# A change to a kernel

A Trainium2 kernel in raw Bass. Each change is traced through the code before it is run; then its result is given, and at the end why.

## The inputs

From the reference program:

~~~python
kernel_name = 'mk_gnn_ffn_d2_gnn_r16_5592f5'
~~~

The reference program's inputs, by name, type and shape:

~~~text
x: float32 [3125, 256]
src: int32 [103125]
dst: int32 [103125]
L0_gnn_W: float32 [4, 64, 256]
L0_gnn_att: float32 [4, 128]
L0_ffn_sW1: float32 [256, 256]
L0_ffn_sb1: float32 [256]
L0_ffn_sW2: float32 [256, 128]
L0_ffn_sb2: float32 [128]
L0_ffn_sW3: float32 [128, 256]
L0_ffn_sb3: float32 [256]
L0_ffn_eW1: float32 [4, 256, 128]
L0_ffn_eb1: float32 [4, 128]
L0_ffn_eW2: float32 [4, 128, 64]
L0_ffn_eb2: float32 [4, 64]
L0_ffn_eW3: float32 [4, 64, 256]
L0_ffn_eb3: float32 [4, 256]
L0_ffn_gW: float32 [256, 4]
L0_ffn_gb: float32 [4]
L1_gnn_W1: float32 [256, 256]
L1_gnn_b1: float32 [256]
L1_gnn_W2: float32 [256, 256]
L1_gnn_b2: float32 [256]
L1_gnn_a: float32 [1]
L1_ffn_attention_mask: float32 [8, 1, 1, 256]
L1_ffn_wr: float32 [256, 1]
L1_ffn_br: float32 [1]
L1_ffn_w1: float32 [256, 1024]
L1_ffn_b1: float32 [1024]
L1_ffn_w2: float32 [1024, 256]
L1_ffn_b2: float32 [256]
~~~

## The kernel

This version passes the check below. Parts that the changes do not touch are left out, as marked.

~~~python
import concourse.bass as bass
from concourse import mybir
from contextlib import ExitStack, contextmanager
import itertools
FP32 = mybir.dt.float32
BF16 = mybir.dt.bfloat16
FP32R = mybir.dt.float32r
I32 = mybir.dt.int32
ALU = mybir.AluOpType
ACT = mybir.ActivationFunctionType
AXX = mybir.AxisListType.X
N = 3125
P = 125
T = N // P
U = 5
F = 256
KF = F // 128
# ... lines 18 to 35 left out
QB = U * P
# ... lines 37 to 45 left out
SPLIT = ((0, 112), (112, P))
TOPK = N // 2 - 1
BITS = 4
NQ = 2 ** BITS
NR = 32 // BITS
# ... lines 51 to 56 stand in the diff
def scope(nc, k=None):
    with ExitStack() as ctx:
        own = ExitStack()
        sems = []
        def sb(name, shape, dt):
            return ctx.enter_context(nc.sbuf_tensor(name, shape, dt))
        def pb(name, shape, dt):
            return ctx.enter_context(nc.psum_tensor(name, shape, dt))
        def sem(name):
            sems.append(own.enter_context(nc.semaphore(name)))
            return sems[-1]
        yield sb, pb, sem
# ... lines 69 to 107 left out
def setup_phase(k):
    nc = k.nc
    with scope(nc) as (sb, pb, sem):
# ... lines 111 to 135 left out
def edges_and_projection_phase(k):
    nc = k.nc
    v, a, t_, g = nc.vector, nc.scalar, nc.tensor, nc.gpsimd
# ... lines 139 to 141 left out
    with scope(nc, k) as (sb, pb, sem):
        X = k.X
        zs = k.arena[:, :].bitcast(FP32).rearrange("p (t s) -> p t s", t=T)[:, :, 0:HEADS * D1]
        HT = sb("hT_batch", [128, 2, KF, QB], FP32)
# ... lines 146 to 160 left out
        wide = sb("es_wide", [P, HEADS], FP32)
# ... lines 162 to 203 left out
        pads_set, loaded, consts = sem("pads_set"), sem("loaded"), sem("consts")
# ... lines 205 to 457 left out
                def transposes(i):
                    for b, tiles in enumerate(BANKS):
                        if i:
                            pe.wait_ge(ht_ready, 3 * (i - 1) + b + 1)
                        pe.wait_ge(h_ready, U * i + tiles[-1] + 1)
                        for s, u in enumerate(tiles):
                            for q in range(KF):
                                last = t_.transpose(ps_t[:, b, (s * KF + q) * P:(s * KF + q + 1) * P],
                                                    X[:, i * U + u, q * 128:(q + 1) * 128], k.ident[0:P, 0:P])
                        last.then_inc(t_ready, 1)
# ... lines 468 to 530 left out
def copy_cut_act(a, cut, ps):
    for out, piece in cut_pieces(cut, ps):
        a.activation(out, piece, ACT.Copy)
HB = [(0, 1, 2), (3, 4)]
# ... lines 535 to 541 stand in the diff
def zrows(k):
    return k.arena[:, :].rearrange("p (t h e s) -> p t h e s", t=T, h=HEADS, e=2)
def count_phase(k):
    nc = k.nc
    v, a, t_ = nc.vector, nc.scalar, nc.tensor
    with scope(nc, k) as (sb, pb, sem):
        hots = U * U * 2 * P * 2
# ... lines 549 to 565 stand in the diff
            return zparts(k)[:, bass.ds(t, 1), :, :, c, :].rearrange("p a h e d -> p (a h) e d")
        with nc.Block() as block:
            @block.gpsimd
            def _(pool):
                clear_past(k, pool)
            @block.vector
            def _(dve):
                top_b = k.top[:, :].unsqueeze(1).to_broadcast([P, T, HEADS])
                v.tensor_tensor(out=src_exp[:, :, :, 0], in0=k.es[:, :, :], in1=top_b, op=ALU.subtract)
# ... lines 575 to 578 left out
                v.tensor_scalar(k.dst_exp[:, :, :, 1], u_dst[:, :, :], 0.01, None, ALU.mult)
                v.drain()
                v.tensor_tensor(out=m_dst[:, :, :], in0=u_dst[:, :, :], in1=k.dst_exp[:, :, :, 1], op=ALU.max)
                v.drain()
                v.tensor_tensor(out=k.dst_exp[:, :, :, 0], in0=u_dst[:, :, :], in1=m_dst[:, :, :], op=ALU.subtract)
# ... lines 584 to 616 left out
                with dve.Fori(1, T) as i:
# ... lines 618 to 620 left out
                dve.wait_ge(blk_done, U * T + U)
                for m in range(EARLY):
                    dve.wait_ge(k.mask_done, sum(GROUPS[m]))
                    upper_kinds(k, m)
                    v.drain()
                    lower_kinds(k, m).then_inc(k.kinds_done, GROUPS[m][1])
# ... lines 627 to 633 stand in the diff
                a.activation(src_exp[:, :, :, :], src_exp[:, :, :, :], ACT.Exp)
                a.activation(k.dst_exp[:, :, :, :], k.dst_exp[:, :, :, :], ACT.Exp)
                a.drain().then_inc(exps_done, 1)
                def hist_out(j, w, u):
                    act.wait_ge(hist_done, U * (U * j + w) + u + 1)
                    for b, groups in enumerate(HB):
                        n = len(groups) * G
                        last = a.activation(
# ... lines 642 to 653 stand in the diff
                def second_part(t):
                    act.wait_ge(rest_done, t + 1)
                    a.activation(zpart(t, 1), rest[:, :, :, :], ACT.Copy).then_inc(second_done, 1)
# ... lines 657 to 672 stand in the diff
                    act.wait_ge(blk_stored, 32 * (j + 1))
                    tile(j, 0)
                    with act.Fori(1, U if j < U - 1 else U - EARLY) as w:
                        tile(j, w)
                act.wait_ge(k.ed_first, 32)
                act.wait_ge(blk_stored, 32 * U + 32)
# ... lines 679 to 686 stand in the diff
                    pe.wait_ge(hot_done, U * i + u + 1)
                    pe.wait_ge(blk_done, U * i + u + 1 - BACK[u] + U)
                    for b, groups in enumerate(HB):
                        for s, gg in enumerate(groups):
                            for c in range(2):
                                last = t_.matmul(ps[0:P, PAIR[u], b, s * P:(s + 1) * P],
# ... lines 693 to 736 stand in the diff
                            sp.dma_start(k.counts[:, j * QB:(j + 1) * QB].rearrange("(t p) d -> p t d", p=P)[lo_:hi_],
                                         blk[j % 2][lo_:hi_, :, :]).then_inc(blk_stored, 16)
def more_windows_phase(k, r):
    nc = k.nc
    v, t_, g = nc.vector, nc.tensor, nc.gpsimd
    with scope(nc) as (sb, pb, sem):
# ... lines 743 to 746 left out
        win, rel, rq_i, rq_f = (k.kinds_mem[:, c * 2 * keys:(c + 1) * 2 * keys].bitcast(I32 if c == 2 else FP32).rearrange("p (u w) -> p u w", u=U)
# ... lines 748 to 781 left out
def store_last_block(k, sp):
    for lo_, hi_ in SPLIT:
        sp.dma_start(k.counts[:, (U - 1) * QB:N].rearrange("(t p) d -> p t d", p=P)[lo_:hi_],
                     k.blk[lo_:hi_, :, :]).then_inc(k.blk_stored, 16)
def clear_low_phase(k):
    nc = k.nc
    with scope(nc) as (sb, pb, sem):
        zero = k.kinds_mem[:, 0:N]
        zero_set, cleared = sem("zero_set"), sem("cleared")
        with nc.Block() as block:
# ... lines 792 to 795 left out
            @block.sync
# ... lines 797 to 803 stand in the diff
                with sp.Fori(0, T) as t:
                    sp.dma_start(k.counts_low[bass.ds(t * P, P), :], zero[:, :]).then_inc(cleared, 16)
                sp.wait_ge(cleared, 16 * T)
def more_counts_phase(k):
    nc = k.nc
    v, t_ = nc.vector, nc.tensor
    with scope(nc) as (sb, pb, sem):
        acc = k.kinds_mem[:, 0:2 * N].bitcast(FP32).rearrange("p (t c) -> p t c", t=T)
        high, low = (k.kinds_mem[:, (2 + c) * N:(3 + c) * N].rearrange("p (t c) -> p t c", t=T) for c in range(2))
        hots = U * P * 2
        row_hot, col_hot = (k.kinds_all[:, 4 * N + c * hots:4 * N + (c + 1) * hots].rearrange("p (u r c) -> p u r c", u=U, c=2) for c in range(2))
        ps = pb("m_ps", [128, 2, 512], FP32)
        in_done, hot_done, hist_done, sum_done, stored = sem("m_in"), sem("m_hot"), sem("m_hist"), sem("m_sum"), sem("m_stored")
        def tile(counts, i):
            return counts.rearrange("(t p) d -> p t d", p=P)[:, :, bass.ds(i * P, P)]
        with nc.Block() as block:
            @block.sync
            def _(sp):
                sp.sem_inc(stored, 32)
                with sp.Fori(0, T) as i:
                    sp.wait_ge(stored, 32 * (i + 1))
                    sp.dma_start(high[:, :, :], tile(k.counts, i)).then_inc(in_done, 16)
                    sp.dma_start(low[:, :, :], tile(k.counts_low, i)).then_inc(in_done, 16)
                    sp.wait_ge(sum_done, i + 1)
                    sp.dma_start(tile(k.counts, i), high[:, :, :]).then_inc(stored, 16)
                    sp.dma_start(tile(k.counts_low, i), low[:, :, :]).then_inc(stored, 16)
                sp.wait_ge(stored, 32 * (T + 1))
# ... lines 831 to 854 left out
            def _(pe):
                with pe.Fori(0, T) as i:
                    for u in range(U):
                        pe.wait_ge(hot_done, U * i + u + 1)
                        for b, groups in enumerate(HB):
                            for s, gg in enumerate(groups):
                                for c in range(2):
# ... lines 862 to 868 stand in the diff
        tile = k.kinds_mem[:, 0:N].rearrange("p (t c) -> p t c", t=T)
        tr, absent, junk = (k.kinds_mem[:, c * N:(c + 1) * N] for c in range(1, 4))
# ... lines 871 to 892 stand in the diff
                    pe.wait_ge(tile_in, 16 * (i + 1))
                    for t in range(T):
                        last = t_.matmul(ps[0:P, t // TQ, (t % TQ) * P:(t % TQ + 1) * P], tile[:, t, :], k.ident_bf[0:P, 0:P],
                                         start=True, stop=True)
                    last.then_inc(tr_psum, 1)
            @block.vector
            def _(dve):
                if with_max:
                    dve.wait_ge(es_loaded, 16 * HEADS)
                with dve.Fori(0, T) as i:
                    dve.wait_ge(tr_psum, i + 1)
# ... lines 904 to 918 left out
                    v.nop().then_inc(tr_done, 1)
# ... lines 920 to 923 left out
def gat_attend_phase(k, name, planes):
    nc = k.nc
    v, a, t_ = nc.vector, nc.scalar, nc.tensor
# ... lines 927 to 930 left out
    with scope(nc) as (sb, pb, sem):
        ec = k.es_mask
        has = sb(name + "has_edge", [P, T, HEADS], FP32)
# ... lines 934 to 950 left out
        act_passed = sem(name + "act_passed")
# ... lines 952 to 1107 left out
GROUPS = ((0, 4), (4, 4), (8, 4), (12, 4), (16, 4), (20, 5))
# ... lines 1109 to 1112 left out
    first = 4 * (m % RING)
# ... lines 1114 to 1140 left out
def gat_separable_phase(k):
    nc = k.nc
    v, a, t_ = nc.vector, nc.scalar, nc.tensor
    NM = len(GROUPS)
# ... lines 1145 to 1151 left out
    with scope(nc, k) as (sb, pb, sem):
# ... lines 1153 to 1157 left out
        num, den = k.num, k.den
# ... lines 1159 to 1163 left out
        cnt_in = [sem(f"cnt_in{m}") for m in range(NM)]
        ed_in = [sem(f"ed_in{h}") for h in range(HEADS)]
        mask_done, kinds_done, group_done = k.mask_done, k.kinds_done, sem("group_done")
        bank_done, slope_done, bank_free = sem("bank_done"), sem("slope_done"), sem("bank_free")
        act_passed = sem("act_passed")
        def data(b):
            return (b + U - 1) % U
        with nc.Block() as block:
# ... lines 1172 to 1175 left out
            def _(sp):
                sp.sem_inc(group_done, NM - 1)
                sp.sem_inc(bank_free, 2 * U)
# ... lines 1179 to 1183 left out
                def load_cnt(j, m):
                    t0, n = GROUPS[m]
                    for lo_, hi_ in SPLIT:
                        sp.dma_start(cnt[lo_:hi_, t0:t0 + n, :],
                                     k.counts.rearrange("(t p) d -> p t d", p=P)[lo_:hi_, t0:t0 + n, bass.ds(j * QB, QB)]).then_inc(cnt_in[m], 16)
                sp.wait_ge(mask_done, T)
                sp.wait_ge(k.blk_stored, 32 * U + 32)
                store_last_block(k, sp)
                sp.wait_ge(mask_done, 2 * T)
                for lo_, hi_ in SPLIT:
                    sp.dma_start(k.X[lo_:hi_, :, :], k.x.rearrange("(t p) f -> p t f", p=P)[lo_:hi_]).then_inc(x_in, 16)
                sp.wait_ge(k.blk_stored, 32 * U + 64)
                with sp.Fori(1, U) as b:
                    for h in range(HEADS - 1):
                        sp.wait_ge(mask_done, T * (HEADS * (b - 1) + h + 1))
                        load_ed(b - 1, h)
                    for m in range(NM):
                        if m == NM - 2:
                            sp.wait_ge(mask_done, T * HEADS * b)
                            load_ed(b - 1, HEADS - 1)
                        sp.wait_ge(kinds_done, T * (HEADS * b - 1) + sum(GROUPS[m]))
                        load_cnt(b - 1, m)
            @block.scalar
            def _(act):
                def scaled(b, h, some):
                    q = HEADS * b + h
                    for u in some:
                        pos = ORDER.index(u)
                        act.wait_ge(bank_free, U * q + U + pos + 1)
                        act.sem_inc(act_passed, 1)
                        act.wait_ge(bank_done, U * q + pos + 1)
                        act.sem_inc(act_passed, 1)
                        a.activation(slope[:, u, :], ps[0:P, BANK[h % 2][u], WP:WP + W3], ACT.Copy,
                                     scale=k.dst_exp[:, bass.ds(U * data(b) + u, 1), h, 1:2].rearrange("p a e -> p (a e)")).then_inc(slope_done, 1)
                def masks(b, h, m, part, first):
# ... lines 1219 to 1227 stand in the diff
                    if part[0] == 0 and m == RING - 1:
                        if not (first and h == 0):
                            act.wait_ge(bank_done, U * (HEADS * b + h))
                            act.sem_inc(act_passed, 1)
                    elif part[0] == 0:
                        act.wait_ge(group_done, (NM - 1) * (HEADS * b + h) + (m + RING + 1 if m < RING else m - RING + NM))
                        act.sem_inc(act_passed, 1)
                    for s in range(*part):
                        mask_tile(k, h, t0 + s, slots_of(m)[0] + s).then_inc(mask_done, 1)
                def block_masks(b, first):
                    for h in range(HEADS):
                        before = None if first and h == 0 else (b, h - 1) if h else (b - 1, HEADS - 1)
# ... lines 1240 to 1253 left out
            def _(dve):
                def make_kinds(b, h, m):
# ... lines 1256 to 1259 left out
                    dve.wait_ge(mask_done, T * q + t0 + n)
                    above = upper_kinds(k, m)
                    if m == WHOLE and h in WHOLE_HEADS:
                        above.then_inc(kinds_done, n)
                        return
                    v.drain()
                    lower_kinds(k, m).then_inc(kinds_done, n)
# ... lines 1267 to 1281 left out
                def block_kinds(b, first):
                    for h in range(HEADS):
                        before = None if first and h == 0 else (b, h - 1) if h else (b - 1, HEADS - 1)
# ... lines 1285 to 1345 left out
def moe_phase(k):
    nc = k.nc
    v, a, t_ = nc.vector, nc.scalar, nc.tensor
# ... lines 1349 to 1356 left out
    with scope(nc, k) as (sb, pb, sem):
        H = sb("h_moe", [P, U, F], FP32)
        HT = sb("hT_moe", [128, KF, QB], FP32)
# ... lines 1360 to 1419 left out
        with nc.Block() as block:
            @block.sync
            def _(sp):
# ... lines 1423 to 1438 left out
                    sp.dma_start(b3[r * E1:r * E1 + EX, :], wr["L0_ffn_eb3"]).then_inc(b3_in, 16)
                    sp.dma_start(b3[r * E1 + EX:(r + 1) * E1, :], wr["L0_ffn_sb3"].rearrange("(a f) -> a f", a=1)).then_inc(b3_in, 16)
# ... lines 1441 to 1447 stand in the diff
            @block.gpsimd
            def _(pool):
# ... lines 1450 to 1683 left out
            def _(pe):
                def transposes(i, first):
                    for b, tiles in enumerate(BANKS):
                        if not first and b == 0:
                            pe.wait_ge(share_out, 2 * PAIRS * i)
                        pe.wait_ge(h_ready, U * i + tiles[-1] + 1)
                        for s, u in enumerate(tiles):
                            for q in range(KF):
                                last = t_.transpose(ps_t[:, b, (s * KF + q) * P:(s * KF + q + 1) * P],
                                                    H[:, u, q * 128:(q + 1) * 128], k.ident[0:P, 0:P])
                        last.then_inc(t_ready, 1)
                def layers(i, first=False):
                    def free(m):
# ... lines 1697 to 1813 left out
SURE = TOPK - QB - (TOPK - QB) % P
SURE_T = T - U
NTS = SURE // P
# ... lines 1817 to 1820 left out
    def __init__(self, sb, sem, name, tiles, take, groups, memory=None):
        self.T, self.take, self.NT = tiles, take, groups
# ... lines 1823 to 1851 left out
        self.mask_done, self.mask_psum = sem(name + "mask_done"), sem(name + "mask_psum")
# ... lines 1853 to 1889 left out
def choice_places(dve, v, k, s, pos, ids, memory_free=lambda: None):
# ... lines 1891 to 1893 left out
    v.drain().then_inc(s.mask_done, 1)
# ... lines 1895 to 1930 left out
def choice_masks(pe, t_, k, s):
    pe.wait_ge(s.mask_done, 1)
# ... lines 1933 to 1935 left out
def choice_ids(pe, t_, s):
    for t in range(s.T):
        if t % 2 == 0 and t // 2 in s.parts:
            pe.wait_ge(s.hot_done, s.parts.index(t // 2) + 1)
# ... lines 1940 to 1946 stand in the diff
    NS = U * len(counts)
# ... lines 1948 to 1954 stand in the diff
    Q_LAST = 4 * U - 1
    COUNTS_AT = ((0, 13), (0, 17), (0, 20), (0, 24), (1, 4), (1, 9), (1, 14), (1, 19)) if len(counts) == 1 else ()
# ... lines 1957 to 1962 stand in the diff
        pa, ring, rstd, c_in = k.pa, k.ring, k.rstd, k.c_in
        pb_ = sb(name + "parts_b", [P, T, X2], FP32R)
        ROWS = [pa, pb_, pa, pb_]
        wide = sb(name + "wide", [P, RF, QB], FP32R)
        tmp = sb(name + "tmp", [P, U, F], FP32)
        spare_mem = sb(name + "meansT", [128, U * F], FP32)
        meansT = spare_mem[:, 0:KF * QB].rearrange("p (q c) -> p q c", q=KF)
# ... lines 1970 to 1974 left out
        resid_last = raw
# ... lines 1976 to 1985 stand in the diff
        slope = k.slope
        st = sb(name + "bn_st", [P, U, 6], FP32)
        mv = sb(name + "bn_mv", [P, U, 2], FP32)
        ps = pb(name + "ps", [128, U, 512], FP32)
        ps_w = pb(name + "ps_w", [128, 3, 512], FP32)
        s1.put_sums(ps_w[0:P, 0, 0:NR * NQ], ps_w[0:P, 2, 0:4 * SURE_T], ps_w[0:P, 1, 0:2 * NTS])
        b_in, w_in, next_in = sem(name + "b_in"), sem(name + "w_in"), sem(name + "next_in")
        wide_done, wide_used, sum_done, c_out = (sem(name + "wide_done"), sem(name + "wide_used"), sem(name + "sum_done"),
# ... lines 1994 to 2001 left out
        weights_done, x_stored = sem(name + "weights_done"), sem(name + "x_stored")
# ... lines 2003 to 2021 stand in the diff
                            counts_in(0, 0, s)
                    with sp.Fori(1 if n == 0 else 0, U if n < 3 else U - 2) as i:
                        for s in range(NS):
                            counts_in(n, i, s)
                for i in range(U - 2, U):
                    for part in range(len(LAST)):
                        for s in range(NS):
# ... lines 2029 to 2035 left out
            def _(pool):
# ... lines 2037 to 2057 left out
                for i in range(U - 1):
# ... lines 2059 to 2062 left out
                    pool.dma_start(rows_of_block(k.x_dram, i)[:, :, F:XR], k.stat[:, tiles, :]).then_inc(x_stored, 16)
# ... lines 2064 to 2067 left out
                pool.wait_ge(wide_done, TB * chunk_of(U, 0) + RB * U)
# ... lines 2069 to 2075 left out
            def _(pe):
                def sums_across(n, i, after):
                    rows = ROWS[n]
                    q = U * n + i
                    for s in range(NS):
# ... lines 2081 to 2083 left out
                        for some in turns:
                            for w in range(U):
# ... lines 2086 to 2088 left out
                                for c in some:
                                    c0, c1 = COLS[c]
# ... lines 2091 to 2169 left out
            def _(dve):
# ... lines 2171 to 2301 left out
                for n in range(3):
                    if n == 1:
                        dve.wait_ge(wide_done, TB * U + RB * U)
# ... lines 2305 to 2339 left out
                choice_places(dve, v, k, s1, k.early_pos, k.early_ids, lambda: dve.wait_ge(wide_done, TB * chunk_of(U, 0) + RB * U))
# ... lines 2341 to 2343 left out
            def _(act):
# ... lines 2345 to 2348 left out
                act.sem_inc(wide_done, RB * U)
                act.sem_inc(wide_used, RF)
                def hi(n, i):
                    act.wait_ge(top_done, U * (n + 1) + i + 1)
                    a.activation(ROWS[(n + 1) % 2][:, bass.ds(i * U, U), F:2 * F], tmp[:, :, :], ACT.Copy).then_inc(hi_done, 1)
                def widen(n, i, before):
                    q = U * n + i
                    for s in range(NS):
                        for w in range(U):
                            t = s * U + w
# ... lines 2359 to 2367 stand in the diff
                            else:
                                a.activation(wide[:, t % RF, :], tile, ACT.Copy).then_inc(wide_done, 1)
# ... lines 2370 to 2373 left out
                for n in range(3):
# ... lines 2375 to 2378 left out
                    with act.Fori(1, U) as i:
# ... lines 2380 to 2383 left out
                for i, root_at in ((U - 2, 4 * U), (U - 1, 3 * U)):
                    for part, some in enumerate(LAST):
                        c0, c1 = some[0] * P, (some[-1] + 1) * P
                        chunk = chunk_of(i, part)
                        for t in range(TB):
                            s = t // U
# ... lines 2390 to 2398 stand in the diff
    X, wr = k.X, k.args
    HB8 = HIDDEN // 128
    TAIL = TOPK - (NT - 1) * P
    GROUP = ((0, 3), (3, NTS - 3), (NTS, 3), (NTS + 3, NT - NTS - 3))
# ... lines 2403 to 2406 left out
    last = slice(L * U, T)
# ... lines 2408 to 2410 left out
    def banks(g):
# ... lines 2412 to 2414 left out
    with scope(nc) as (sb, pb, sem):
        H = sb("f_h", [P, NT, F], FP32)
        late = sb("f_rows_in", [P, NT - NTS, XR], FP32)
        HT = sb("f_hT", [128, 2, KF, QB], FP32)
# ... lines 2419 to 2421 left out
        A = sb("f_a", [128, HB8, QB], FP32)
# ... lines 2423 to 2435 left out
        s = Choice(sb, sem, "f_", T, TOPK - SURE, NT - NTS)
# ... lines 2437 to 2452 left out
        with nc.Block() as block:
            @block.sync
            def _(sp):
# ... lines 2456 to 2461 left out
                sp.dma_start(rows_of_block(k.x_dram, L)[:, :, F:XR], k.stat[:, last, :]).then_inc(x_stored, 16)
# ... lines 2463 to 2582 left out
            def _(act):
                a.activation(warm[:, :], k.eps[:, :], ACT.Gelu_apprx_tanh)
                def copies(g):
                    t0, n = GROUP[g]
                    for b, tiles in enumerate(banks(g)):
                        act.wait_ge(t_ready, sum(BANKN[0:g]) + b + 1)
                        for i, u in enumerate(tiles):
                            m = ROWS[t0 + u]
                            done = a.activation(HT[:, g % 2, :, u * P:u * P + m],
# ... lines 2592 to 2606 left out
            def _(pe):
                def transposes(g):
                    t0, n = GROUP[g]
                    for b, tiles in enumerate(banks(g)):
                        if g:
                            pe.wait_ge(ht_ready, sum(BANKN[0:g]))
                        for i, u in enumerate(tiles):
                            c = t0 + u
                            m = ROWS[c]
                            pe.wait_ge(h_ready, c + 1)
                            for q in range(KF):
                                done = t_.transpose(ps_t[:, b, (i * KF + q) * P:(i * KF + q) * P + m],
                                                    H[0:m, c, q * 128:(q + 1) * 128], k.ident[0:m, 0:m])
                        done.then_inc(t_ready, 1)
                def hidden(g, after={}):
                    pe.wait_ge(ht_ready, sum(BANKN[0:g + 1]))
                    n = cols(g)
                    for o in range(HB8):
# ... lines 2625 to 2627 left out
                        for q in range(KF):
                            done = t_.matmul(ps_f[:, m % 2, 0:n], w1[:, q, o * 128:(o + 1) * 128], HT[:, g % 2, q, 0:n],
                                             start=(q == 0), stop=(q == KF - 1))
                        done.then_inc(f_done, 1)
                        if o in after:
                            after[o]()
                def results(g, after={}):
                    t0, n = GROUP[g]
                    pe.wait_ge(f_out, HB8 * (g + 1))
                    for b, tiles in enumerate(banks(g)):
                        if g > 1:
                            pe.wait_ge(o_free, sum(BANKN[0:g - 2]) + min(b + 1, BANKN[g - 2]))
                        for i, u in enumerate(tiles):
                            m = ROWS[t0 + u]
                            for o in range(HB8):
                                done = t_.matmul(ps_o[0:m, g % 2, b, i * F:(i + 1) * F], A[:, o, u * P:u * P + m], w2[:, o, :],
                                                 start=(o == 0), stop=(o == HB8 - 1))
                                if u == tiles[-1] and o == HB8 - 1:
                                    done.then_inc(o_done, 1)
# ... lines 2647 to 2669 left out
def program(nc, **args):
# ... lines 2671 to 2673 left out
    (k.x, k.src, k.dst, k.L0_gnn_W, k.L0_gnn_att) = (args[n] for n in ("x", "src", "dst", "L0_gnn_W", "L0_gnn_att"))
    k.args = args
    k.out = args["out"]
    def dram(name, shape, dt):
        return nc.dram_tensor(name, shape, dt, kind="Internal").ap()
    k.z_dram = dram("z_dram", [T, P, HEADS, D1], FP32)
    k.es_dram = dram("es_dram", [T, HEADS, P], FP32)
    k.ed_dram = dram("ed_dram", [HEADS, T, P], FP32)
# ... lines 2682 to 2695 stand in the diff
        k.iota_row = sb("iota_row", [128, P], BF16)
        k.es = sb("es", [P, T, HEADS], FP32)
# ... lines 2698 to 2708 left out
        k.dst_exp = sb("dst_exp", [P, T, HEADS, 2], FP32)
        k.num_mem = sb("head_sums", [P, HEADS * U * D1], FP32)
        k.num = k.num_mem[:, :].rearrange("p (h u c) -> p h u c", h=HEADS, u=U)
# ... lines 2712 to 2714 left out
        with nc.sbuf_tensor("iota_mem", [128, GROUPS[2][1] * HEADS * WP], BF16) as k.iota_mem, nc.sbuf_tensor("arena", [P, ARENA], BF16) as k.arena:
# ... lines 2716 to 2719 left out
            with nc.sbuf_tensor("ed_rows", [P, HEADS, QB], FP32) as k.ed_b, nc.sbuf_tensor("blk", [P, T * QB + 1], BF16) as blk_mem, \
                    nc.sbuf_tensor("kinds_mem", [128, T * QB + 2 * N + 1], BF16) as k.kinds_all:
                k.kinds_mem = k.kinds_all[0:P]
                k.blk = blk_mem[:, 0:T * QB].rearrange("p (t d) -> p t d", t=T)
                count_phase(k)
                with nc.If_cmp(rounds.val, 2, "IS_GE"):
                    enter_branch(nc)
                    clear_past_phase(k)
                    clear_low_phase(k)
# ... lines 2729 to 2736 stand in the diff
                with nc.Else():
                    enter_branch(nc)
# ... lines 2739 to 2746 stand in the diff
        k.ffn_w1 = sb("ffn_w1", [128, KF, HIDDEN], FP32)
        k.ffn_b1 = sb("ffn_b1", [128, HIDDEN // 128], FP32)
        k.eps = sb("x_eps", [P, 1], FP32)
        k.slope = sb("x_slope", [P, 1], FP32)
# ... lines 2751 to 2758 stand in the diff
        k.wr_b = sb("router_w", [P, F], FP32)
        k.br_b = sb("router_b", [P, 1], FP32)
# ... lines 2761 to 2767 left out
        k.above_i = sb("above_i", [P, NQ - 1], I32)
# ... lines 2769 to 2778 stand in the diff
_INS = ['x', 'src', 'dst', 'L0_gnn_W', 'L0_gnn_att', 'L0_ffn_sW1', 'L0_ffn_sb1', 'L0_ffn_sW2', 'L0_ffn_sb2', 'L0_ffn_sW3',
        'L0_ffn_sb3', 'L0_ffn_eW1', 'L0_ffn_eb1', 'L0_ffn_eW2', 'L0_ffn_eb2', 'L0_ffn_eW3', 'L0_ffn_eb3', 'L0_ffn_gW',
# ... lines 2781 to 2797 left out
~~~

## The check

Each version is built for the chip and then run in the instruction-level simulator with its race detector on. The run must end, and the outputs must be finite and agree with the reference within bounds. A version can fail by a data race, a semaphore race, a deadlock, NaN or inf, wrong values, a read of memory that it has not written, or a refusal by the build. The simulator fills memory that was never written with NaN and refuses most reads of bytes that still belong to an earlier tile.

## Change 1, to the kernel above

~~~diff
--- before.py
+++ after.py
@@ -51,6 +51,10 @@
 XR = F + 4
 RB = 3
 CSPLIT = ((0, 112), (112, P))
+RP = 640
+CUT = 384
+COUNT_ROWS = (U - 1) * QB + RP
+COUNT_PITCH = 3136
 class Env:
     pass
 @contextmanager
@@ -535,7 +539,6 @@
 PAIR = [0, 1, 2, 0, 1]
 BACK = [2, 2, 5, 3, 3]
 TQ = 4
-TR_AFTER = [(0, 1), (2,), (3, 4), (5,), (6,)]
 NTB = (T + TQ - 1) // TQ
 def zparts(k):
     return zrows(k)[:, :, :, :, 0:W3].rearrange("p t h e (c d) -> p t h e c d", c=3)
@@ -549,17 +552,14 @@
         hot = k.x_mem[:, :, :].rearrange("p t f -> p (t f)").bitcast(BF16)[:, 0:hots].rearrange("p (u g e r c) -> p u g e r c", u=U, g=U, e=2, c=2)
         row_hot, col_hot = hot[:, :, :, 0, :, :], hot[:, :, :, 1, :, :]
         blk = [k.blk, k.kinds_mem[:, 0:T * QB].rearrange("p (t d) -> p t d", t=T)]
-        tr = k.kinds_mem[:, T * QB:T * QB + 2 * N].rearrange("p (a s) -> p a s", a=2)
         u_dst = sb("u_dst", [P, T, HEADS], FP32)
         m_dst = sb("m_dst", [P, T, HEADS], FP32)
         src_exp = sb("src_exp", [P, T, HEADS, 2], FP32)
         zs = k.arena[:, :].bitcast(FP32).rearrange("p (t s) -> p t s", t=T)[:, :, 0:HEADS * D1]
         full, rest = (k.num_mem[:, c * HEADS * 2 * D1:(c + 1) * HEADS * 2 * D1].rearrange("p (h e d) -> p h e d", h=HEADS, e=2) for c in range(2))
         ps = pb("ps_hist", [128, 3, 2, 512], FP32)
-        ps_tr = pb("ps_tr", [128, 2, 512], FP32)
         hot_done, hist_done, blk_done = sem("hot_done"), sem("hist_done"), sem("blk_done")
-        tr_psum, tr_done = sem("tr_psum"), sem("tr_done")
-        blk_stored, tr_stored = k.blk_stored, k.tr_stored
+        blk_stored = k.blk_stored
         terms_done, exps_done = sem("terms_done"), sem("exps_done")
         scaled, first_done, rest_done, second_done = sem("z_scaled"), sem("z_first"), sem("z_rest_done"), sem("z_second")
         def zpart(t, c):
@@ -627,7 +627,6 @@
                 v.drain()
             @block.scalar
             def _(act):
-                act.sem_inc(tr_done, 2)
                 act.sem_inc(blk_done, U)
                 act.sem_inc(first_done, 1)
                 act.wait_ge(terms_done, 1)
@@ -642,12 +641,6 @@
                             blk[j % 2][:, :, bass.ds(w * P + u * G * U + groups[0] * G, n)],
                             ps[0:P, PAIR[u], b, 0:n * T].rearrange("p (d t) -> p t d", t=T), ACT.Copy)
                     last.then_inc(blk_done, 1)
-                def tr_out(i, banks):
-                    for r in banks:
-                        n = min(TQ, T - r * TQ)
-                        act.wait_ge(tr_psum, NTB * i + r + 1)
-                        a.activation(tr[:, bass.ds(i % 2, 1), r * TQ * P:(r * TQ + n) * P].rearrange("p a c -> p (a c)"),
-                                     ps_tr[0:P, r % 2, 0:n * P], ACT.Copy).then_inc(tr_done, 1)
                 def first_part(t):
                     act.wait_ge(scaled, t + 1)
                     a.activation(zpart(t, 0), full[:, :, :, :], ACT.Copy).then_inc(first_done, 1)
@@ -657,16 +650,12 @@
                 def tile(j, w, early=None):
                     i = U * j + w
                     first = j == 0 and isinstance(w, int)
-                    if not first:
-                        act.wait_ge(tr_stored, 32 * i)
                     for u in range(U):
                         hist_out(j, w, u)
                         if u == 0 and not first:
                             second_part(i - 1)
                         if u == 1:
                             first_part(i)
-                        if not first:
-                            tr_out(i - 1, TR_AFTER[u])
                         if early is not None and u < GROUPS[early][1]:
                             mask_tile(k, 0, GROUPS[early][0] + u, slots_of(early)[0] + u).then_inc(k.mask_done, 1)
                 for j in range(U):
@@ -679,8 +668,6 @@
                 for m in range(EARLY):
                     tile(U - 1, U - EARLY + m, m)
                 second_part(T - 1)
-                act.wait_ge(tr_stored, 32 * T)
-                tr_out(T - 1, range(NTB))
             @block.tensor
             def _(pe):
                 def histogram(i, u):
@@ -693,44 +680,20 @@
                                                  col_hot[:, u, gg, :, c], row_hot[:, u, gg, :, c],
                                                  start=(c == 0), stop=(c == 1))
                     last.then_inc(hist_done, 1)
-                def transposes(j, w, banks):
-                    for r in banks:
-                        pe.wait_ge(tr_done, NTB * (U * j + w) + r + 1 + (1 if r == 0 else 0))
-                        for s in range(min(TQ, T - r * TQ)):
-                            last = t_.matmul(ps_tr[0:P, r % 2, s * P:(s + 1) * P],
-                                             blk[j % 2][:, r * TQ + s, bass.ds(w * P, P)],
-                                             k.ident_bf[0:P, 0:P], start=True, stop=True)
-                        last.then_inc(tr_psum, 1)
-                def tile(j, w, before):
-                    i = U * j + w
+                for u in range(U):
+                    histogram(0, u)
+                with pe.Fori(1, T) as i:
                     for u in range(U):
                         histogram(i, u)
-                        if before:
-                            if u == 0:
-                                pe.wait_ge(blk_done, U * i + U)
-                            transposes(*before, TR_AFTER[u])
-                for j in range(U):
-                    tile(j, 0, (j - 1, U - 1) if j else None)
-                    with pe.Fori(1, U) as w:
-                        tile(j, w, (j, w - 1))
-                pe.wait_ge(blk_done, U * T + U)
-                transposes(U - 1, U - 1, range(NTB))
             @block.sync
             def _(sp):
                 sp.sem_inc(blk_stored, 64)
-                sp.sem_inc(tr_stored, 64)
                 for lo_, hi_ in SPLIT:
                     sp.dma_start(k.ed_b[lo_:hi_, :, :],
                                  k.ed_dram[:, (U - 1) * U:T, :].rearrange("h t p -> h (t p)").unsqueeze(0).to_broadcast([hi_ - lo_, HEADS, QB]))\
                         .then_inc(k.ed_first, 16)
                 for j in range(U):
-                    with sp.Fori(0, U) as w:
-                        i = j * U + w
-                        sp.wait_ge(tr_done, NTB * (i + 1) + 2)
-                        sp.wait_ge(tr_stored, 32 * i + 64)
-                        for lo_, hi_ in SPLIT:
-                            sp.dma_start(k.countsT.rearrange("(t p) s -> t p s", p=P)[bass.ds(i, 1), lo_:hi_, :].rearrange("a p s -> (a p) s"),
-                                         tr[lo_:hi_, bass.ds(i % 2, 1), :].rearrange("p a s -> p (a s)")).then_inc(tr_stored, 16)
+                    sp.wait_ge(blk_done, U * U * (j + 1) + U)
                     if j < U - 1:
                         sp.wait_ge(blk_stored, 32 * j + 64)
                         for lo_, hi_ in SPLIT:
@@ -797,7 +760,6 @@
             def _(sp):
                 sp.wait_ge(k.ed_first, 32)
                 sp.wait_ge(k.blk_stored, 32 * U + 32)
-                sp.wait_ge(k.tr_stored, 32 * T + 64)
                 store_last_block(k, sp)
                 sp.wait_ge(k.blk_stored, 32 * U + 64)
                 sp.wait_ge(zero_set, 1)
@@ -862,7 +824,7 @@
                                     last = t_.matmul(ps[0:P, b, s * P:(s + 1) * P], col_hot[:, gg, :, c], row_hot[:, gg, :, c],
                                                      start=(c == 0), stop=(c == 1))
                         last.then_inc(hist_done, 1)
-def transpose_counts_phase(k, name, counts, countsT, with_max, plane):
+def transposed_sums_phase(k, name, counts, with_max, plane):
     nc = k.nc
     v, t_ = nc.vector, nc.tensor
     with scope(nc) as (sb, pb, sem):
@@ -871,22 +833,20 @@
         mx1 = sb(name + "mx1", [P, HEADS], FP32)
         ps = pb(name + "ps", [128, NTB, 512], FP32)
         es_row = k.arena[0:P, 0:2 * HEADS * N].bitcast(FP32).rearrange("p (h n) -> p h n", h=HEADS)
-        tile_in, tr_psum, tr_done, stored = sem(name + "tile_in"), sem(name + "psum"), sem(name + "done"), sem(name + "stored")
+        tile_in, tr_psum, tr_done = sem(name + "tile_in"), sem(name + "psum"), sem(name + "done")
         es_loaded = sem(name + "es_loaded")
         with nc.Block() as block:
             @block.sync
             def _(sp):
-                sp.sem_inc(stored, 16)
+                sp.sem_inc(tr_done, 1)
                 if with_max:
                     for h in range(HEADS):
                         sp.dma_start(es_row[:, h, :].rearrange("q (t p) -> q t p", p=P),
                                      k.es_dram[:, h, :].unsqueeze(0).to_broadcast([P, T, P])).then_inc(es_loaded, 16)
                 with sp.Fori(0, T) as i:
-                    sp.wait_ge(stored, 16 * (i + 1))
+                    sp.wait_ge(tr_done, i + 1)
                     sp.dma_start(tile[:, :, :], counts.rearrange("(t p) d -> p t d", p=P)[:, :, bass.ds(i * P, P)]).then_inc(tile_in, 16)
-                    sp.wait_ge(tr_done, i + 1)
-                    sp.dma_start(countsT[bass.ds(i * P, P), :], tr[:, :]).then_inc(stored, 16)
-                sp.wait_ge(stored, 16 * (T + 1))
+                sp.wait_ge(tr_done, T + 1)
             @block.tensor
             def _(pe):
                 with pe.Fori(0, T) as i:
@@ -1219,9 +1179,6 @@
                     t0, n = GROUPS[m]
                     if first and h == 0 and m < EARLY:
                         return
-                    if first and h == 0 and m == NM - 1:
-                        act.wait_ge(k.tr_stored, 32 * T + 64)
-                        act.sem_inc(act_passed, 1)
                     if m == 0 and part[0] == 0 and not first:
                         act.wait_ge(ed_in[h], 32 * b)
                         act.sem_inc(act_passed, 1)
@@ -1441,7 +1398,7 @@
                 for s in range(RB):
                     src = k.counts[s * QB:(s + 1) * QB, 0:QB].rearrange("(t p) d -> p t d", p=P)
                     for lo_, hi_ in CSPLIT:
-                        sp.dma_start(k.ring[lo_:hi_, s, :, :], src[lo_:hi_]).then_inc(k.c_in[s], 16)
+                        sp.dma_start(k.ring[lo_:hi_, s, :, 0:QB], src[lo_:hi_]).then_inc(k.c_in[s], 16)
                 sp.wait_ge(cleared, 1)
                 for e in range(EX):
                     sp.dma_start(w2p[:, e, (e % 2) * H2:(e % 2 + 1) * H2], wr["L0_ffn_eW2"][e]).then_inc(w_in, 16)
@@ -1940,7 +1897,7 @@
         last = t_.matmul(s.ps_ids, s.hot_lo[:, t // 2, :, t % 2], s.ids2[:, t, :, :].rearrange("p e c -> p (e c)"),
                          start=(t == 0), stop=(t == s.T - 1))
     last.then_inc(s.ids_psum, 1)
-def convolutions_phase(k, name, counts, countsT, later):
+def convolutions_phase(k, name, counts, wide_counts, later):
     nc = k.nc
     v, a, t_ = nc.vector, nc.scalar, nc.tensor
     X = k.X
@@ -1948,7 +1905,6 @@
     TB = NS * U
     NB = 4 * U
     RF = 5
-    STEPS = [counts, countsT, counts, countsT]
     LAST = ((0, 1, 2), (3, 4)) if len(counts) == 1 else (tuple(range(U)),)
     COLS = ((0, 3 * P + 1), (3 * P, QB))
     TAKE = ((0, 3 * P), (3 * P, QB))
@@ -1957,6 +1913,9 @@
     MASKS_AT = (1, 22) if len(counts) == 1 else None
     def chunk_of(i, part):
         return Q_LAST - 1 + (i - U + 2) * len(LAST) + part
+    def loaded(n, chunk, s):
+        before = U * len(counts) * (32 * ((n + 1) // 2) + 16 * U * (n // 2))
+        return before + (16 * U if n % 2 else 32) * (len(counts) * (chunk - U * n) + s // U + 1)
     def sums_before(i):
         return (U - 1) * (Q_LAST - 1) + (i - U + 2) * (U - len(LAST))
     with scope(nc, later) as (sb, pb, sem):
@@ -1976,10 +1935,9 @@
         s1 = Choice(sb, sem, name + "c_", SURE_T, SURE, NTS, k.hots_mem)
         eps = k.eps
         tab_i = sb(name + "tab_i", [P, T + NQ], I32)
-        num = sb(name + "num", [P, T], FP32)
-        one = sb(name + "one", [P, T], FP32)
-        inv = sb(name + "inv", [P, 2, T], FP32)
-        degree = sb(name + "degree", [P, T], FP32)
+        free = k.dst_exp[:, :, :, :].rearrange("p t h e -> p (t h e)")
+        num, one, degree = (free[:, c * T:(c + 1) * T] for c in range(3))
+        inv = free[:, 3 * T:5 * T].rearrange("p (j t) -> p j t", j=2)
         row_sums = sb(name + "row_sums", [P, U, NS, U], FP32)
         W = sb(name + "w", [128, 2, KF, F], FP32)
         bias = sb(name + "bias", [P, 2, F], FP32)
@@ -2003,19 +1961,28 @@
         with nc.Block() as block:
             @block.sync
             def _(sp):
+                def transposed_in(s, slot, row, n_rows, at):
+                    plane = wide_counts[s // U]
+                    for w in range(U):
+                        t = (s % U) * U + w
+                        sp.dma_start_transpose(ring[:, slot, w, at:at + n_rows],
+                                               plane[row, t * P:t * P + 128]).then_inc(c_in[s % U], 16)
                 def counts_in(n, i, s):
-                    src = STEPS[n][s // U][(s % U) * QB:(s % U + 1) * QB, bass.ds(i * QB, QB)].rearrange("(t p) d -> p t d", p=P)
                     slot = bass.ds((i * NS + (NS * U * n + s)) % RB, 1)
                     sp.wait_ge(wide_done, U * (NS * (U * n + i) + s) + U)
-                    for lo_, hi_ in CSPLIT:
-                        sp.dma_start(ring[lo_:hi_, slot, :, :].rearrange("p a t d -> p (a t) d"), src[lo_:hi_]).then_inc(c_in[s % U], 16)
+                    if n % 2:
+                        transposed_in(s, slot, bass.ds(i * QB, RP), RP, 0)
+                    else:
+                        src = counts[s // U][(s % U) * QB:(s % U + 1) * QB, bass.ds(i * QB, QB)].rearrange("(t p) d -> p t d", p=P)
+                        for lo_, hi_ in CSPLIT:
+                            sp.dma_start(ring[lo_:hi_, slot, :, 0:QB].rearrange("p a t d -> p (a t) d"), src[lo_:hi_]).then_inc(c_in[s % U], 16)
                 def last_counts_in(i, part, s):
                     c0, c1 = LAST[part][0] * P, (LAST[part][-1] + 1) * P
-                    src = STEPS[3][s // U][(s % U) * QB:(s % U + 1) * QB, i * QB + c0:i * QB + c1].rearrange("(t p) d -> p t d", p=P)
+                    at = CUT if c0 else 0
+                    n_rows = (CUT if c1 < QB else RP) - at
                     chunk = NS * chunk_of(i, part) + s
                     sp.wait_ge(wide_done, U * chunk + U)
-                    for lo_, hi_ in CSPLIT:
-                        sp.dma_start(ring[lo_:hi_, chunk % RB, :, c0:c1], src[lo_:hi_]).then_inc(c_in[s % U], 16)
+                    transposed_in(s, slice(chunk % RB, chunk % RB + 1), slice(i * QB + c0, i * QB + c0 + n_rows), n_rows, at)
                 for n in range(4):
                     if n == 0:
                         for s in range(RB, NS):
@@ -2359,9 +2326,9 @@
                             if t in before:
                                 before[t]()
                             if w == 0:
-                                act.wait_ge(c_in[s % U], 32 * (len(counts) * q + s // U + 1))
+                                act.wait_ge(c_in[s % U], loaded(n, q, s))
                             act.wait_ge(wide_used, TB * q + t + 1)
-                            tile = ring[:, bass.ds((i * NS + (NS * U * n + s)) % RB, 1), w, :].rearrange("p a d -> p (a d)")
+                            tile = ring[0:P, bass.ds((i * NS + (NS * U * n + s)) % RB, 1), w, 0:QB].rearrange("p a d -> p (a d)")
                             if n == 0:
                                 a.activation(wide[:, t % RF, :], tile, ACT.Copy,
                                              accum_out=row_sums[:, bass.ds(i, 1), s, w:w + 1].rearrange("p a c -> p (a c)")).then_inc(wide_done, 1)
@@ -2390,9 +2357,10 @@
                             if part == 0 and t == root_at:
                                 roots(i - 1)
                             if t % U == 0:
-                                act.wait_ge(c_in[s % U], 32 * (len(counts) * chunk + s // U + 1))
+                                act.wait_ge(c_in[s % U], loaded(3, chunk, s))
                             act.wait_ge(wide_used, TB * chunk + t + 1)
-                            a.activation(wide[:, t % RF, c0:c1], ring[:, (NS * chunk + s) % RB, t % U, c0:c1], ACT.Copy).then_inc(wide_done, 1)
+                            at = CUT if c0 else 0
+                            a.activation(wide[:, t % RF, c0:c1], ring[0:P, (NS * chunk + s) % RB, t % U, at:at + c1 - c0], ACT.Copy).then_inc(wide_done, 1)
 def ffn_phase(k):
     nc = k.nc
     v, a, t_ = nc.vector, nc.scalar, nc.tensor
@@ -2682,14 +2650,13 @@
     k.key_win = dram("key_win", [SROWS, WIN], FP32)
     k.rows_dram = dram("rows_dram", [2, HEADS, T, P], FP32)
     k.x_dram = dram("x_dram", [N, XR], FP32)
-    k.counts = dram("counts", [N, N], BF16)
-    k.countsT = dram("countsT", [N, N], BF16)
-    k.counts_low = dram("counts_low", [N, N], BF16)
-    k.countsT_low = dram("countsT_low", [N, N], BF16)
+    k.counts_wide = dram("counts", [COUNT_ROWS, COUNT_PITCH], BF16)
+    k.counts_low_wide = dram("counts_low", [COUNT_ROWS, COUNT_PITCH], BF16)
+    k.counts, k.counts_low = k.counts_wide[0:N, 0:N], k.counts_low_wide[0:N, 0:N]
     with scope(nc) as (sb, pb, sem):
         k.win_in, k.more_in = sem("win_in"), sem("more_in")
         k.blk_stored, k.ed_first = sem("blk_stored"), sem("ed_first")
-        k.tr_stored, k.mask_done, k.kinds_done = sem("tr_stored"), sem("mask_done"), sem("kinds_done")
+        k.mask_done, k.kinds_done = sem("mask_done"), sem("kinds_done")
         k.ident = sb("ident", [128, 128], FP32)
         k.ident_bf = sb("ident_bf", [128, 128], BF16)
         k.ones = sb("ones", [128, 128], FP32)
@@ -2729,8 +2696,8 @@
                     with nc.Fori(1, rounds) as r:
                         more_windows_phase(k, r)
                         more_counts_phase(k)
-                    transpose_counts_phase(k, "th_", k.counts, k.countsT, True, 0)
-                    transpose_counts_phase(k, "tl_", k.counts_low, k.countsT_low, False, 1)
+                    transposed_sums_phase(k, "th_", k.counts, True, 0)
+                    transposed_sums_phase(k, "tl_", k.counts_low, False, 1)
                     k.acc = blk_mem[:, :].bitcast(FP32)[:, 0:HEADS * T * D1].rearrange("p (h t c) -> p h t c", h=HEADS, t=T)
                     gat_attend_phase(k, "two_", [k.counts, k.counts_low])
                     gat_finish_phase(k)
@@ -2739,8 +2706,8 @@
                     gat_separable_phase(k)
                 nc.end_all_ifs()
         k.pa = sb("parts_a", [P, T, X2], FP32R)
-        k.ring_mem = sb("ring", [P, RB * U * QB + 1], BF16)
-        k.ring = k.ring_mem[:, 0:RB * U * QB].rearrange("p (a t d) -> p a t d", a=RB, t=U)
+        k.ring_mem = sb("ring", [128, RB * U * RP], BF16)
+        k.ring = k.ring_mem[:, :].rearrange("p (a t d) -> p a t d", a=RB, t=U)
         k.rstd = sb("conv_rstd", [P, T], FP32)
         k.c_in = [sem(f"c_in{s}") for s in range(U)]
         moe_phase(k)
@@ -2751,8 +2718,8 @@
         k.last_rows = k.cut_mem[0:P, :].bitcast(FP32).rearrange("p (u f) -> p u f", u=U)
         k.early_pos = sb("early_pos", [P, SURE_T], FP32)
         k.early_ids = sb("early_ids", [P, NTS], I32)
-        k.early_rows = k.ring_mem[:, 0:2 * NTS * XR].bitcast(FP32).rearrange("p (c f) -> p c f", f=XR)
-        k.hots_mem = k.ring_mem[:, 2 * NTS * XR:RB * U * QB]
+        k.early_rows = k.ring_mem[0:P, 0:2 * NTS * XR].bitcast(FP32).rearrange("p (c f) -> p c f", f=XR)
+        k.hots_mem = k.ring_mem[0:P, 2 * NTS * XR:RB * U * QB]
         k.early_in = sem("early_in")
         k.stat = sb("x_stat", [P, T, 4], FP32)
         k.dot = sb("x_dot", [P, T], FP32)
@@ -2769,10 +2736,10 @@
         with nc.If_cmp(rounds.val, 2, "IS_GE"):
             enter_branch(nc)
             clear_past_phase(k)
-            convolutions_phase(k, "two", [k.counts, k.counts_low], [k.countsT, k.countsT_low], None)
+            convolutions_phase(k, "two", [k.counts, k.counts_low], [k.counts_wide, k.counts_low_wide], None)
         with nc.Else():
             enter_branch(nc)
-            convolutions_phase(k, "one", [k.counts], [k.countsT], k)
+            convolutions_phase(k, "one", [k.counts], [k.counts_wide], k)
         nc.end_all_ifs()
         ffn_phase(k)
         k.past.close()
~~~

### Trace

1. Hunks in order.
 - Constants: RP=640, CUT=384, COUNT_ROWS=4·625+640=3140, COUNT_PITCH=3136. TR_AFTER is dropped.
 - count_phase: `tr`, PSUM `ps_tr`, `tr_psum`, `tr_done`, `tr_stored` and the PE transposes are dropped. PE becomes u-loops over `Fori(1, T)`. SP waits on `blk_done`.
 - clear_low_phase and masks: the `tr_stored` waits are dropped.
 - transposed_sums_phase: no store; `tr_done` paces the tile loads.
 - moe_phase: the preload writes `ring[..., 0:QB]`.
 - convolutions: the counts of odd n arrive by `dma_start_transpose`; a `loaded` function is added; `num/one/degree/inv` move into `k.dst_exp`.
 - ACT reads `ring[0:P, ..., 0:QB]`, or from `at`.
 - program: counts are padded DRAM with views; the ring is 128 partitions by RB·U·640.

2. count_phase, store side. `act.sem_inc(blk_done, U)` gives 5, and each tile adds 5, so block j ends at 5+25(j+1). SP waits for `U * U * (j + 1) + U`: 30 at j=0, 80 at j=2, 130 at j=4, which equals the total 5+125. `blk_stored` starts at 64 and gains 32 per stored block. ACT waits 32(j+1): 96 before block 2 rewrites buffer 0, which is 64 plus block 0's store; 160 before block 4, which is block 2's store. No wait exceeds what arrives.

3. Removed waits. Does anything still need `tr_stored`? It guarded `tr`, in `kinds_mem` after T*QB; no store reads that buffer now. The other hazard there is `blk[1]`, stored for j=1 and 3. ACT waits `blk_stored, 32 * U + 32` = 192 = 64+4·32 before the early masks, so those reads are over. The removed `act_passed` increment has no waiter in the printed lines; left-out lines may hold one.

4. PE rewrite. `histogram` keeps `blk_done, U * i + u + 1 - BACK[u] + U`. At i=1, u=0: 9, less the initial 5, is 4 evacuations, that is u=0..3 of tile 0, and u=3 held PAIR 0. At u=2, BACK 5: 8−5+5=8, three real ones, through u=2 of tile 0, same pair. At u=3, i=24: 124−3+5=126, 121 real, which includes u=0 of this tile. Each rewrite of a PSUM pair follows its evacuation. Removing the transposes also removes reads of `blk` by PE, so no WAR remains there.

5. transposed_sums_phase. SP sets `tr_done` to 1; trip i waits i+1, so trip 0 starts, trip 1 needs one DVE increment, and the final wait T+1 matches T increments. PE's trip i needs `tile_in`, issued after DVE's trip i−1, so PSUM and `tile` are reused in order, provided the left-out DVE lines before `v.nop().then_inc(tr_done, 1)` drain. This branch runs only for rounds ≥ 2.

6. Transposed values. The old tile was countsT[(sU+w)P+p, i·QB+d] = counts[i·QB+d, tP+p]. The new source is `plane[row, t * P:t * P + 128]` with row start i·QB, so ring[p, w, d] holds that same element for p<125, d<625. The values agree.

7. Bounds. Rows: i=4 gives 2500+640=3140, exactly COUNT_ROWS. Columns: t=24 gives 3000+128=3128 ≤ 3136. In the last parts, (0,1,2): c0=0, c1=375, n_rows=384; (3,4): at=384, n_rows=256, rows up to 2500+375+256=3131. ACT reads `at:at + c1 - c0` = 0:375 and 384:634, all inside what landed. In the two-plane branch the single part reads 0:625 of 640.

8. Are unwritten bytes consumed? Rows 3125..3139 and columns 3125..3127 of the counts are never stored in the printed lines, so the transposes carry NaN into ring columns past 625 (past 634 in a second part) and, for t=24, partitions 125..127. Both ACT reads are limited to `ring[0:P, ...]` and to the real columns. The NaN stays in padding; whether the simulator objects to a DMA moving such bytes is not settled by the code.

9. Transpose legality. The Trainium skill's DMA page asks for HWDGE, SBUF destination, 2-byte dtype, partition count a multiple of 16 and 32-byte alignment. It is issued by SP, bf16, 128 partitions; 640, 384 and 256 are multiples of 16. Offsets are 1280 B per tile row and 768 B for CUT, both multiples of 32; the ring's base cannot be formed from the printed lines. The destination is [128, 1, n]: both callers pass a one-long slice deliberately. The page warns of two transposing streams in flight; all the printed transposes issue from SP.

10. Semaphore values. `loaded(1, 5, 0)`, one plane: before = 5·32=160, plus 80, giving 240. Arrivals: five even chunks at 32, then five transposes at 16 = 80: 240. For n=2: 5(32+80)=560, plus 32. For n=3, last chunk 21 (i=4, part 1): before 5(64+80)=720, plus 80·7=1280; arrivals are three full chunks and four part chunks, 7·80. With two planes, before doubles and `s // U` counts the plane. All agree.

11. Can increments from two loads mix on one `c_in`? The same `c_in` returns after NS=5 chunks, while `wide_done, U * chunk + U`, less the preset 15, requires chunk−3 consumed. ACT consumed the earlier load only after its full sum, so nothing is shared in flight. That same chain orders rewrites of a slot, padding included. `early_rows` and `hots_mem` alias the ring; the printed users wait for `wide_done` at TB·22+15, after every chunk's transposes landed.

12. `k.dst_exp` reuse. 5T floats are needed and T·HEADS·2 held, so HEADS ≥ 3 suffices; its value is left out, though `rest` fitting `num_mem` sets no limit. It is allocated at program scope, and its printed readers (among them ACT scale in gat_separable) end with earlier blocks. The writers of `num` and the rest are in left-out lines that previously initialised the same-named tiles.

13. Space. The ring goes from 18752 to 19200 B, +448; convolutions give back 5·100=500 B. In moe_phase the 448 is not given back and the total cannot be formed. PSUM only shrinks.

14. Weighing. No race, lost wait or wrong index follows from the printed lines. The riskiest new access is the padded transpose reading never-written DRAM; `ring[0:P, ..., 0:QB]` keeps it out of the arithmetic. Residual doubts are the builder's acceptance of the register-offset transposes, and space in moe_phase. The forecast is a pass.

Verdict before the run: it passes the check (chance of passing: 69 in 100).

### Result

The version produced NaN or inf.

~~~text
NonfiniteError: counts has 1920 nan elements, 2.34375%
~~~

## Trying a fix

Step 8 found the access and left the refusal open. The message's 2.34375% makes `counts` a 640 by 128 source, 81920 elements; its 1920 NaN are 640 rows times columns 3125 to 3127 at t=24. The padding, rows 3125 to 3139 too, needs defined values in both planes.

~~~diff
--- before.py
+++ after.py
@@ -561,4 +561,8 @@
         hot_done, hist_done, blk_done = sem("hot_done"), sem("hist_done"), sem("blk_done")
         blk_stored = k.blk_stored
+        pad_set, pad_stored = sem("pad_set"), sem("pad_stored")
+        pad_cols, pad_rows, pad_parts = COUNT_PITCH - N, COUNT_ROWS - N, 112
+        pad_run = COUNT_PITCH // pad_parts
+        pad = k.kinds_mem[:, T * QB:T * QB + pad_rows * pad_run]
         terms_done, exps_done = sem("terms_done"), sem("exps_done")
         scaled, first_done, rest_done, second_done = sem("z_scaled"), sem("z_first"), sem("z_rest_done"), sem("z_second")
@@ -569,4 +573,5 @@
             def _(pool):
                 clear_past(k, pool)
+                nc.gpsimd.memset(pad[:, :], 0.0).then_inc(pad_set, 1)
             @block.vector
             def _(dve):
@@ -693,4 +698,11 @@
                                  k.ed_dram[:, (U - 1) * U:T, :].rearrange("h t p -> h (t p)").unsqueeze(0).to_broadcast([hi_ - lo_, HEADS, QB]))\
                         .then_inc(k.ed_first, 16)
+                sp.wait_ge(pad_set, 1)
+                for plane in (k.counts_wide, k.counts_low_wide):
+                    sp.dma_start(plane[0:N, N:COUNT_PITCH].rearrange("(t p) c -> p t c", p=P),
+                                 pad[:, 0:T * pad_cols].rearrange("p (t c) -> p t c", t=T)).then_inc(pad_stored, 16)
+                    sp.dma_start(plane[N:COUNT_ROWS, :].rearrange("r (p c) -> p r c", p=pad_parts),
+                                 pad[0:pad_parts, :].rearrange("p (r c) -> p r c", r=pad_rows)).then_inc(pad_stored, 16)
+                sp.wait_ge(pad_stored, 64)
                 for j in range(U):
                     sp.wait_ge(blk_done, U * U * (j + 1) + U)
~~~

Both branches follow `count_phase`, so zeros reach every padding byte before any transpose reads it. They come from 420 elements of the memory that `tr` left free, so SBUF does not grow; the column stores need 275. Four stores give exactly 64. The risks are a left-out user of that memory, two further semaphores, and wrong values or a race in the transposed path that the NaN hid. Chance of passing: 77 in 100.

The patched version passed the check.

The run confirms that zeroing the padding ends the refusal and that no later fault follows in the simulator; the patched version was not run on a chip. The patch cures the read and keeps the change. It proves neither store alone. The count alone would also fit i=4 with t below 24, where 15 rows by 128 columns make 1920. The order of the loads decides for columns 3125 to 3127: in n=1, SP issues the window of i=0 and t=24 before any window of i=4.

## Why change 1 failed

The rule comes from the check: memory never written holds NaN, and a DMA that reads it as bf16, as here, fails the version, whatever a consumer later keeps. Before the change the plain DMAs of odd n read only inside the N by N elements of `countsT`, all stored, so no padding existed.

The padding never entered the arithmetic. A transpose only moves elements, so by the code a chip would carry stale padding harmlessly (not run). The zeros therefore meet the check's rule on unwritten memory; by the printed lines they change no output value.

The trace in hindsight. Step 8 found the unwritten rows and columns, then left open "whether the simulator objects to a DMA moving such bytes". The stated check settled it: this DMA's read of memory not written is a failure. The DMA source is itself a read, so the consumer's slice could not close the question. Step 14 carried the same assumption into the forecast by naming that slice.

Step 7 measured rows up to 3140 and columns up to 3128 against the allocation. Setting them against the stored extent, `k.counts_wide[0:N, 0:N]`, shows the unwritten elements before any run. The patched version leaves those bounds alone and stores zeros there. The recounted semaphore values in steps 2, 4, 10 and 11 hold.

To carry over. When a change pads a tensor so that a wider read, such as a fixed-width DMA transpose, stays in bounds, compare each source window with what is stored, as well as with the allocation. Under this check the DMA's own read counts, even if every consumer slices the padding away.
